# A change to a kernel

A Trainium2 kernel in raw Bass. Each change is traced through the code before it is run; then its result is given, and at the end why.

## The inputs

From the reference program:

~~~python
kernel_name = 'mk_decoder_preln_d1_seqx_r8_f8a738'
~~~

The reference program's inputs, by name, type and shape:

~~~text
x: float32 [16, 64, 256]
ctx_2048: float32 [16, 64, 256]
mask_BxS2_bk0: bool [16, 64]
L0_attn_Wq: float32 [256, 256]
L0_attn_bq: float32 [256]
L0_attn_Wk: float32 [256, 256]
L0_attn_bk: float32 [256]
L0_attn_Wv: float32 [256, 256]
L0_attn_bv: float32 [256]
L0_attn_Wo: float32 [256, 256]
L0_attn_bo: float32 [256]
L0_ffn_up_kernel: float32 [256, 1024]
L0_ffn_up_bias: float32 [1024]
L0_ffn_down_kernel: float32 [1024, 256]
L0_ffn_down_bias: float32 [256]
~~~

## The kernel

This version passes the check below. Parts that the changes do not touch are left out, as marked.

~~~python
from contextlib import ExitStack
import concourse.bass as bass
from concourse import mybir
F32 = mybir.dt.float32
F32R = mybir.dt.float32r
BF16 = mybir.dt.bfloat16
F16 = mybir.dt.float16
U32 = mybir.dt.uint32
U16 = mybir.dt.uint16
U8 = mybir.dt.uint8
ALU = mybir.AluOpType
ACT = mybir.ActivationFunctionType
AX_X = mybir.AxisListType.X
P = 128
B, S, E = 16, 64, 256
H = 16
D = E // H
F = 1024
TILES = B * S // P
HALF = TILES // 2
HT = HALF * P
EC = E // P
HC = P // D
ROWG = P // 2
HR = ROWG // D
UNITS = TILES * EC
FC = F // P
BLOCK = 32
KB = P // BLOCK
LN_EPS = 1e-5
ACT_SCALE = 1024.0
MASKED = -1e30
OTHER_ROW = -2e30
ROUNDER = 96.0
EXPONENT16 = 0x7F80
S_RING = 4
GT = 2
GROUPS = TILES // GT
GN = GT * P
GELU_RING = 4
H_RING = 5
LN1, LN2, LN3 = range(3)
NORM_ON_ACT = (LN2, LN3,)
UP, DOWN = range(2)
WQ, WK, WV, WO = range(4)
BQ, BK, BV = 0, EC, 2 * EC
BUP = 3 * EC
def stages():
    table = {}
    def add(name, at, engine, us, after=(), banks=(), read_by=None):
        read_by = [read_by] if isinstance(read_by, tuple) else list(read_by or [])
        table[(name, at)] = (engine, us, list(after), tuple(banks), read_by)
    def layer_norm(n, t, before):
        ring = XN_RING[n]
        add("stats", (n, t), "dve", 0.55, before)
        add("rstd", (n, t), "pool", 1.1 if n in NORM_ON_ACT else 0.85, [("stats", (n, t))])
        reused = [("turn", (n, t - len(ring)))] if t >= len(ring) else []
        add("norm", (n, t), "act" if n in NORM_ON_ACT else "dve", 0.28 if n in NORM_ON_ACT else 0.32, [("rstd", (n, t))] + reused)
        last = ("low", (t,)) if n == LN3 else ("turn_copy", (n, t))
        add("turn", (n, t), "pe", 0.22, [("norm", (n, t))], [ln_bank(n, t)], last)
        add("turn_copy", (n, t), "act", 0.27, [("turn", (n, t))])
        if n == LN3:
            add("low", (t,), "dve", 0.33, [("turn_copy", (n, t))])
    loads = (("load_x", (0,), 2.0), ("load_x", (1,), 0.4), ("load_x", (2,), 0.4), ("load_x", (3,), 0.4),
             ("load_v", (), 0.9), ("load_x", (HALF,), 1.5), ("load_biases", (), 0.1), ("load_qk", (), 1.5),
             ("load_alibi", (), 1.5), ("load_rows", (), 0.4), ("load_blocks", (), 3.0), ("load_weights", (), 3.0),
             ("load_row_biases", (), 0.8), ("load_o", (), 0.8), ("load_mask", (), 0.3), ("load_ctx", (), 6.0))
    before = []
    for name, at, us in loads:
        add(name, at, "dma", us, before)
        before = [(name, at)]
    keys = {}
    for h in range(2):
        tiles = range(h * HALF, (h + 1) * HALF)
        for t in tiles:
            layer_norm(LN1, t, [("load_x", (min(t, HALF),))])
            add("add_bo", (t,), "pool", 0.7, [("norm", (LN1, t)), ("load_row_biases", ())])
        turned = [("turn_copy", (LN1, t)) for t in tiles]
        for c in range(EC):
            add("q", (h, c), "pe", 1.77, turned + [("load_qk", ())], [qk_bank("q", h, c)], ("q_copy", (h, c)))
            add("q_copy", (h, c), "act", 0.6, [("q", (h, c)), ("qk_bias", ())])
            copies = [("k_copy", (h, c))] * (K_HEADS[h, c] > 0) + [("k_rest", (h, c))] * (K_HEADS[h, c] < HR)
            add("k", (h, c), "pe", 1.77, turned + [("load_qk", ())], [qk_bank("k", h, c)], ("k_flat", (h, c)))
            add("k_flat", (h, c), "act", 0.5, [("k", (h, c))] + (keys[0, c] if h else []))
            if K_HEADS[h, c] > 0:
                add("k_copy", (h, c), "act", 0.715 * K_HEADS[h, c], [("k_flat", (h, c)), ("qk_bias", ())])
            if K_HEADS[h, c] < HR:
                add("k_rest", (h, c), "dve", 0.46 * (HR - K_HEADS[h, c]), [("k_flat", (h, c)), ("qk_bias", ())])
            keys[h, c] = copies
        for pair in range(2):
            add("v", (h, pair), "pe", 1.9, turned[:2 * pair + 2] + [("load_v", ())], [v_bank(h, pair)],
                [("v_even", (h, pair)), ("v_odd", (h, pair))])
            add("v_even", (h, pair), "act", 0.49, [("v", (h, pair)), ("v2_zero", (h,))])
            add("v_odd", (h, pair), "dve", 0.6, [("v", (h, pair)), ("v2_zero", (h,))])
        add("v2_zero", (h,), ("pool", "dve")[h], 2.5)
    add("x_fill", (), "pool", 1.4)
    add("rows_copy", (), "act", 1.1, [("load_rows", ())])
    add("qk_bias", (), "dve", 0.4, [("load_biases", ())])
    for t in range(TILES):
        h = t // HALF
        add("scores", (t,), "pe", 1.02, [("q_copy", (h, c)) for c in range(EC)] + keys[h, 0] + keys[h, 1], [0, 1],
            [("add", (EC * t + r,)) for r in range(EC)])
    for u in range(UNITS):
        t, r = divmod(u, EC)
        h = t // HALF
        reused = [("prob_T", (u - S_RING,))] if u >= S_RING else [("rows_copy", ()), ("load_alibi", ())]
# ... lines 107 to 112 left out
        reused = [("attn_turn", (u - 2,))] if u >= 2 else []
        add("pv", (u,), "pe", 0.59, [("prob_copy", (u,)), ("v_even", (h, 1)), ("v_odd", (h, 1))] + reused, [4],
            ("normalise", (u,)))
        add("normalise", (u,), "dve", 0.45, [("pv", (u,))])
        add("attn_turn", (u,), "pe", 0.14, [("normalise", (u,))], [ATTN_BANK], ("attn_copy", (u,)))
        add("attn_copy", (u,), "act", 0.27, [("attn_turn", (u,))])
    for t in range(TILES):
        add("out_proj", (t,), "pe", 0.93, [("attn_copy", (EC * t + EC - 1,)), ("load_o", ())], [5], ("x1", (t,)))
        add("x1", (t,), "dve", 0.34, [("out_proj", (t,)), ("add_bo", (t,))])
        layer_norm(LN2, t, [("x1", (t,))])
        add("x_scores", (t,), "pe", 0.6, [("turn_copy", (LN2, t)), ("load_ctx", ()), ("x_table", ())], [7], ("x_exp", (t,)))
        add("x_max", (t,), "dve", 0.24, [("x_scores", (t,))])
        reused = [("x_prob_T", (t - 2,))] if t >= 2 else []
        add("x_exp", (t,), "act", 0.4, [("x_max", (t,))] + reused)
        add("x_prob_T", (t,), "pe", 0.12, [("x_exp", (t,))], [6], ("x_prob_copy", (t,)))
        add("x_prob_copy", (t,), "act", 0.18, [("x_prob_T", (t,)), ("valid", ())] + ([("x_read", (t - 2,))] if t >= 2 else []))
        add("x_scale", (t,), "dve", 0.1, [("x_exp", (t,))])
        add("x_read", (t,), "pe", 0.47, [("x_prob_copy", (t,))], [5], ("x2", (t,)))
        add("x2", (t,), "dve", 0.39, [("x_read", (t,)), ("x_scale", (t,))])
        layer_norm(LN3, t, [("x2", (t,))])
        add("add_down", (t,), "pool", 0.7, [("norm", (LN3, t))])
    add("x_table", (), "dve", 0.9, [("x_fill", ()), ("load_mask", ())])
    add("valid", (), "dve", 0.6, [("load_mask", ())])
    for m in (UP, DOWN):
        for j in range(4):
            add("amax", (m, j), "dve", 0.6, [("load_blocks", ()) if m == UP else ("reload", (0,))])
        add("binade", (m,), "dve", 0.42, [("amax", (m, 3))])
        parts = 2 if m == UP else 1
        for j in range(parts):
            add("scale_T", (m, j), "pe", 0.48, [("binade", (m,))], [6], ("scale_copy", (m, j)))
            add("scale_copy", (m, j), "act", 0.5, [("scale_T", (m, j))])
        for s in range(4):
# ... lines 145 to 148 left out
        reused = [("q_out", (UP, 1))] if m == DOWN else []
        add("q_cut", (m,), "dve", 1.15, [("load_weights", ()) if m == UP else ("reload", (1,))] + reused)
        add("q_inverse", (m,), "dve", 0.6, [("spread_copy", (4 * m + 3,))] + reused)
        before = [("q_cut", (m,)), ("q_inverse", (m,))]
        for name, us in (("q_divide", 1.13), ("q_exponent", 0.6), ("q_step", 0.6), ("q_add", 1.13), ("q_round", 1.13),
                         ("q_clip", 0.6)):
            add(name, (m,), "dve", us, before)
            before = [(name, (m,))]
        for j in range(2):
            add("q_out", (m, j), "dve", 0.6 if m == UP else 1.13, before)
    add("reload", (0,), "sp", 5.0, [("amax", (UP, 3))])
    add("reload", (1,), "sp", 5.0, [("q_cut", (UP,))])
    for g in range(GROUPS):
        tiles = range(g * GT, (g + 1) * GT)
        for f in range(FC):
            i = FC * g + f
            lows = [("low", (t,)) for t in tiles]
            add("up", (i,), "pe", 0.4, lows + [("q_out", (UP, 1))], [i % 2], ("gelu", (i,)))
            reused = [("split", (i - GELU_RING,))] if i >= GELU_RING else keys[1, 0] + keys[1, 1]
            reused += [("down", (i - H_RING,))] if i >= H_RING else []
            add("gelu", (i,), "act", 0.73, [("up", (i,))] + reused)
            add("split", (i,), "dve", 0.33, [("gelu", (i,))])
            banks = [2 + g % 2] if f == 0 else []
            add("down", (i,), "pe", 0.53, [("split", (i,)), ("q_out", (DOWN, 1))], banks, ("final", (tiles[-1],)))
        for t in tiles:
            add("final", (t,), "dve", 0.33, [("down", (FC * g + FC - 1,)), ("add_down", (t,))])
            add("store", (t,), "sp", 1.0, [("final", (t,))])
    return table
ACT_TABLE = {"exp": "exp", "x_exp": "exp", "gelu": "gelu"}
ACT_TABLE_US = 1.3
PE_WINDOW_US = 3.413
START_US = 1.1
PE_BUSY = 0.385
URGENCY = {
    "attn_turn": 278, "v_odd": 164, "quant": 142, "pv": 129, "load_o": 60, "normalise": 58, "spread": 55,
    "gelu": 51, "out_proj": 43, "x_table": 38, "load_rows": 37, "x_scale": 33, "split": 32, "v_even": 31,
    "load_x": 29, "load_row_biases": 28, "load_blocks": 28, "x1": 28, "scale_copy": 25, "x_scores": 22,
    "load_up": 21, "x_mask": 21, "load_qk": 20, "load_alibi": 20, "k_rest": 19, "spread_copy": 18, "v_own": 16,
    "final": 15, "stats": 14, "q_cut": 13, "max": 12, "q_round": 12, "v_move": 11, "v_copy": 9, "v_spread": 9,
    "amax": 8, "store": 8, "add_bo": 7, "load_vo": 6, "attn_copy": 6, "x_prob_copy": 5, "k": 5, "q": 5,
    "q_clip": 5, "x_prob_T": -5, "low": -5, "x_max": -5, "add_down": -7, "add": -9, "prob_copy": -9,
    "q_exponent": -9, "k_copy": -11, "k_flat": -12, "q_inverse": -13, "q_divide": -14, "load_weights": -14,
    "load_ctx": -16, "norm": -16, "q_out": -17, "x2": -19, "up": -19, "scores": -23, "q_add": -25,
    "binade": -27, "valid": -29, "qk_bias": -32, "scale_T": -34, "v2_zero": -35, "reload": -36, "x_fill": -37,
    "centre": -38, "rows_copy": -38, "rstd": -40, "load_biases": -41, "down": -42, "q_copy": -42,
    "load_mask": -43, "load_v": -45, "x_read": -47, "q_step": -48, "exp": -48, "x_exp": -60, "prob_T": -87,
    "turn": -87, "v": -142,
}
DRIFT = {
    "v2_zero": 48.0, "binade": 27.2, "k": 26.4, "load_x": 16.0, "reload": 12.8, "low": 12.4, "v_copy": 12.0,
    "x_prob_T": 10.0, "turn": 9.5, "spread_copy": 6.8, "add_bo": 6.8, "x_mask": 6.4, "out_proj": 6.4,
    "x_scale": 6.0, "max": 4.8, "pv": 4.0, "q_clip": 3.2, "v_spread": 3.2, "prob_T": 3.0, "attn_turn": 2.6,
    "up": 2.0, "q": 1.6, "prob_copy": 1.4, "scores": 1.2, "attn_copy": 1.2, "rstd": 0.6, "down": -0.2,
    "stats": -0.3, "split": -0.4, "x_exp": -0.8, "spread": -1.2, "scale_T": -2.1, "k_flat": -2.4, "x1": -2.4,
    "x_scores": -2.8, "q_add": -3.2, "normalise": -3.8, "centre": -4.0, "norm": -4.7, "add_down": -7.6,
    "turn_copy": -9.3, "v_even": -9.6, "scale_copy": -10.7, "final": -11.2, "v_odd": -13.6, "q_step": -16.0,
    "q_inverse": -20.8, "store": -23.2, "v_move": -24.0, "q_exponent": -99.2,
}
PATIENCE = {
    "dve": 0.1, "pe": 0.1, "pool": 0.04, "act": 0.0,
}
def schedule(hop=0.19, urgency=URGENCY, drift=DRIFT, patience=PATIENCE):
    table = stages()
    names = {}
    for name, at in table:
        line = (name, at[0]) if name in ("stats", "rstd", "norm", "turn", "turn_copy") else name
        if line in names:
            table[(name, at)][2].append(names[line])
        names[line] = (name, at)
    followers = {key: [] for key in table}
    for key, (_, _, after, _, _) in table.items():
        for other in after:
            followers[other].append(key)
    way = {}
    def way_from(key):
        if key not in way:
            way[key] = table[key][1] + hop + max((way_from(f) for f in followers[key]), default=0.0)
        return way[key]
    for key in reversed(list(table)):
        way_from(key)
    count = {}
    for name, at in table:
        way[name, at] += urgency.get(name, 0.0) + drift.get(name, 0.0) * count.get(name, 0)
        count[name] = count.get(name, 0) + 1
    ended, bank_reader, free_at = {}, {}, {}
    left = {key: len(after) for key, (_, _, after, _, _) in table.items()}
    ready = {key for key in table if not left[key]}
    order = []
    act_table = None
    pe_used = {}
    while ready:
        starts = {}
        for key in ready:
            engine, _, after, banks, _ = table[key]
            readers = [r for b in banks for r in bank_reader.get(b, [])]
            if all(r in ended for r in readers):
                starts[key] = max([free_at.get(engine, START_US)] + [ended[o] + hop for o in after + readers])
                if ACT_TABLE.get(key[0], act_table) != act_table:
                    starts[key] += ACT_TABLE_US
        first = min(starts, key=lambda k: (starts[k], -way[k], k))
        engine = table[first][0]
        limit = starts[first] + patience.get(engine, 0.06)
        key = max((k for k in starts if table[k][0] == engine and starts[k] <= limit), key=lambda k: (way[k], k))
        _, us, _, banks, read_by = table[key]
        act_table = ACT_TABLE.get(key[0], act_table)
        start = starts[key]
        if engine == "pe":
            window = int(start / PE_WINDOW_US)
            clock = 1.0 if pe_used.get(window - 1, 0.0) >= PE_BUSY * PE_WINDOW_US else 0.5
            here = min(us / clock, (window + 1) * PE_WINDOW_US - start) * clock
            pe_used[window] = pe_used.get(window, 0.0) + here
            if here < us:
                after_clock = 1.0 if pe_used[window] >= PE_BUSY * PE_WINDOW_US else 0.5
                pe_used[window + 1] = us - here
                us = here / clock + (us - here) / after_clock
            else:
                us /= clock
# ... lines 266 to 277 left out
def decoder_layer(nc, x, ctx, ctx_by_feature, ctx_mask, W_qk_T, W_vo_T, biases, row_biases, W_up, W_up_T,
                  W_down, W_down_T, ident_heads, alibi, block_of_row, out):
    order = schedule()
    with ExitStack() as stack:
        def sb(name, shape, dt=F32):
            return stack.enter_context(nc.sbuf_tensor(name, shape, dt))
        def sem(name):
            return stack.enter_context(nc.semaphore(name))
# ... lines 286 to 288 left out
        ident = const[:, 0:P]
# ... lines 290 to 300 left out
        x_mask = sb("x_mask", [S, TILES, P], BF16)
        x_own = sb("x_own", [S, P], BF16)
        valid = sb("valid", [P, TILES])
        stats = sb("stats", [P, 3, TILES, 6])
        mean_var = sb("mean_var", [P, 3, TILES, 2])
        var_eps = sb("var_eps", [P, 3, TILES])
        rstd = sb("rstd", [P, 3, TILES])
# ... lines 308 to 330 left out
        amax = sb("amax", [P, 2, 64])
        amax_floor = sb("amax_floor", [P, 2, 64])
        binade = sb("binade", [P, 2, 64])
        scale_T = sb("scale_T", [BLOCK, F + E], BF16)
# ... lines 335 to 339 left out
        k_flat = h_sb[:, :, :].rearrange("p (c r) n -> p c (r n)", c=EC)
        q_scale = sb("q_scale", [P, 2, 2 * F], BF16)
        q_x, q_code, q_big = [sb(f"q_{name}", [P, 2 * F], BF16) for name in ("x", "code", "big")]
        bank = [stack.enter_context(nc.psum_tensor(f"bank{i}", [P, 512], F32)) for i in range(8)]
        x_loaded = [sem(f"x_loaded{i}") for i in range(HALF + 1)]
        const_loaded = sem("const_loaded")
        qk_loaded, v_loaded, o_loaded = sem("qk_loaded"), sem("v_loaded"), sem("o_loaded")
# ... lines 347 to 374 left out
        v_ready, v_even_ready, v_odd_ready = sem("v_ready"), sem("v_even_ready"), sem("v_odd_ready")
# ... lines 376 to 401 left out
        def load_x_wait(eng, t):
            eng.wait_ge(x_loaded[min(t, HALF)], 16)
        def half_tokens(h, c):
            return xn_T[:, h * HALF:(h + 1) * HALF, c * P:(c + 1) * P]
        def v2_tiles(h, pair):
            first = h * B // 2 + 4 * pair
            return v2[:, first:first + 4, :, :, :]
        def v_tiles(h, pair):
            return bank[v_bank(h, pair)][:, :].rearrange("p (b g d) -> p b g d", b=4, d=D)
        def keys_copied(h, c):
            mine = [(k2_ready[c], sum(K_HEADS[i, c] > 0 for i in range(h + 1)))] if K_HEADS[h, c] > 0 else []
            rest = sum(K_HEADS[i, c] < HR for i in range(h + 1))
            return mine + ([(k2_rest_ready[c], rest)] if K_HEADS[h, c] < HR else [])
        @block.sync
        def _(sp):
            for t in range(HALF):
                sp.dma_start(x_sb[:, t, :], x_tiles[t]).then_inc(x_loaded[t], 16)
            sp.dma_start(x_sb[:, HALF:TILES, :], x_tiles[HALF:TILES].rearrange("t p e -> p t e")).then_inc(
                x_loaded[HALF], 16)
            sp.wait_ge(v_loaded, 16)
            sp.dma_start(alibi_sb[:, :, :], alibi).then_inc(alibi_loaded, 16)
            sp.dma_start(rows_f, block_of_row).then_inc(rows_loaded, 16)
            sp.dma_start(raw_T[:, :].rearrange("p (c k) -> p c k", c=FC),
                         W_up_T.rearrange("(c p) k -> p c k", p=P)).then_inc(raw_T_loaded[UP], 16)
            sp.dma_start(raw[:, :].rearrange("p (c n) -> p c n", c=EC),
                         W_up.rearrange("(c p) n -> p c n", p=P)).then_inc(raw_loaded[UP], 16)
            sp.dma_start(row_biases_all[:, :, :], row_biases.unsqueeze(0).broadcast_to([P, 2, E])).then_inc(
                bias_loaded, 16)
            sp.dma_start(w_T[:, WO, :, :], W_vo_T[1].rearrange("(i p) o -> p i o", p=P)).then_inc(o_loaded, 16)
            for b in range(2):
                sp.dma_start(mask_u8[b * S:(b + 1) * S, :, :],
                             ctx_mask.rearrange("(t b) s -> b t s", b=2)[b].unsqueeze(0).broadcast_to([S, TILES, S])
                             ).then_inc(mask_loaded, 16)
                sp.dma_start(mask_rows_u8[b * S // 2:b * S // 2 + 1, :, :],
                             ctx_mask.rearrange("(t b) s -> b t s", b=2)[b].unsqueeze(0)).then_inc(mask_loaded, 16)
            sp.dma_start(ctx_T[:, :, :, :], ctx_by_feature).then_inc(ctx_loaded, 16)
            sp.dma_start(ctx_sb[:, :, :], ctx.rearrange("(t b) s e -> (b s) t e", b=2)).then_inc(ctx_loaded, 16)
            for stage, at in order:
                if stage == "reload":
                    n, = at
                    if n == 0:
                        sp.wait_ge(amax_ready, 4)
                        sp.dma_start(raw_T[:, :].rearrange("p (c k) -> p c k", c=EC),
                                     W_down_T.rearrange("(c p) k -> p c k", p=P)).then_inc(raw_T_loaded[DOWN], 16)
                    if n == 1:
                        sp.wait_ge(q_cut_done, 1)
                        sp.dma_start(raw[:, :].rearrange("p (c n) -> p c n", c=FC),
                                     W_down.rearrange("(c p) n -> p c n", p=P)).then_inc(raw_loaded[DOWN], 16)
                if stage == "store":
                    t, = at
                    sp.wait_ge(final_ready, t + 1)
                    sp.dma_start(out_tiles[t], x_sb[:, t, :]).then_inc(stored, 16)
            sp.wait_ge(stored, 16 * TILES)
        @block.gpsimd
        def _(pool):
            pool.memset(minus_half[:, :], -0.5).then_inc(half_set, 1)
            def add_bo(t):
                pool.wait_ge(bias_loaded, 16)
                pool.wait_ge(xn_ready[LN1], t + 1)
                pool.tensor_tensor(x_sb[:, t, :], x_sb[:, t, :], bo_all[:, :], ALU.add).then_inc(bo_added, 1)
            pool.wait_ge(half_set, 1)
            steps = 0
            for stage, at in order:
                if stage == "rstd":
# ... lines 466 to 468 left out
                                       ALU.add).then_inc(pool_step, 1)
                    steps += 1
                    pool.wait_ge(pool_step, steps)
                    pool.tensor_tensor(rstd[:, n, t:t + 1], var_eps[:, n, t:t + 1], minus_half[:, :],
                                       ALU.pow).then_inc(rstd_ready[n], 1)
                    if n in NORM_ON_ACT:
                        pool.wait_ge(rstd_ready[n], t + 1)
                        pool.tensor_scalar(shift[:, n, t:t + 1], mean_var[:, n, t, 0:1], rstd[:, n, t:t + 1], -1.0,
                                           ALU.mult, ALU.mult).then_inc(shift_ready[n], 1)
                if stage == "v2_zero" and at[0] == 0:
                    pool.memset(v2[:, 0:B // 2, :, :, :], 0.0).then_inc(v2_zeroed[0], 1)
                    pool.wait_ge(v2_zeroed[0], 1)
                    for j in range(2):
                        pool.memset(v2[j * S:(j + 1) * S, 0:B // 2, :, j, D:D + 1], 1.0).then_inc(v2_ones_set[0], 1)
                        pool.wait_ge(v2_ones_set[0], j + 1)
                if stage == "x_fill":
                    pool.memset(x_mask[:, :, :], OTHER_ROW).then_inc(x_mask_filled, 1)
                    pool.memset(x_own[:, :], 0.0).then_inc(x_own_set, 1)
                    pool.wait_ge(x_own_set, 1)
# ... lines 488 to 505 left out
        def _(act):
            act.dma_start(const[:, :], ident_heads).then_inc(const_loaded, 16)
            act.dma_start(w_T[:, WV, :, :], W_vo_T[0].rearrange("(i p) o -> p i o", p=P)).then_inc(v_loaded, 16)
            act.dma_start(bias_cols[:, :], biases).then_inc(bias_cols_loaded, 16)
            act.dma_start(w_T[:, WQ:WK + 1, :, :], W_qk_T.rearrange("m (i p) o -> p m i o", p=P)).then_inc(qk_loaded, 16)
            for stage, at in order:
                if stage == "norm" and at[0] in NORM_ON_ACT:
# ... lines 513 to 518 left out
                    act.activation(xn[:, ring[t % len(ring)], :], x_sb[:, t, :], ACT.Identity,
                                   bias=shift[:, n, t:t + 1], scale=rstd[:, n, t:t + 1]).then_inc(xn_ready[n], 1)
                if stage == "turn_copy":
                    n, t = at
# ... lines 523 to 527 left out
                    else:
                        act.activation(xn_T[:, t, :], b[:, 0:E], ACT.Copy,
                                       scale=1.0 if n == LN1 else E ** -0.5).then_inc(xn_copied[n], 1)
                if stage == "q_copy":
                    h, c = at
# ... lines 533 to 536 left out
                if stage == "k_flat":
                    h, c = at
                    act.wait_ge(k_ready, EC * h + c + 1)
                    if h:
                        for copied, value in keys_copied(0, c):
                            act.wait_ge(copied, value)
                    act.activation(k_flat[:, c, :], bank[qk_bank("k", h, c)][:, :], ACT.Copy).then_inc(
                        k_flat_ready[c], 1)
                if stage == "k_copy":
# ... lines 546 to 553 left out
                if stage == "v_even":
                    h, pair = at
                    act.wait_ge(v2_zeroed[h], 1)
                    act.wait_ge(v_ready, 2 * h + pair + 1)
                    act.activation(v2_tiles(h, pair)[0:S, :, :, 0, 0:D], v_tiles(h, pair)[0:S], ACT.Copy).then_inc(
                        v_even_ready, 1)
                if stage == "rows_copy":
# ... lines 561 to 586 left out
                if stage == "x_prob_copy":
# ... lines 588 to 592 left out
                    act.activation(xp_T[:, t % 2, :], bank[6][:, 0:P], ACT.Identity,
                                   scale=valid[:, t:t + 1]).then_inc(x_probs_copied, 1)
                if stage == "scale_copy":
                    m, j = at
# ... lines 597 to 624 left out
        def _(dve):
            steps = [0]
            def step(instruction):
                steps[0] += 1
                instruction.then_inc(dve_step, 1)
                dve.wait_ge(dve_step, steps[0])
            def qk_bias():
                dve.wait_ge(bias_cols_loaded, 16)
                dve.wait_ge(const_loaded, 16)
                dve.tensor_scalar(bq_scaled[:, :], bias_cols[:, BQ:BQ + EC], D ** -0.5, None, ALU.mult).then_inc(qk_bias_ready, 1)
                for c in range(EC):
                    dve.tensor_scalar(bk_masked[:, c, :], head_mask, bias_cols[:, BK + c:BK + c + 1], None,
                                      ALU.mult).then_inc(qk_bias_ready, 1)
            for stage, at in order:
                if stage == "qk_bias":
                    qk_bias()
                if stage == "stats":
# ... lines 642 to 648 left out
                    step(dve.bn_stats(stats[:, n, t, :], x_sb[:, t, :]))
                    dve.bn_aggr(mean_var[:, n, t, :], stats[:, n, t, :]).then_inc(var_ready[n], 1)
                if stage == "norm" and at[0] not in NORM_ON_ACT:
                    n, t = at
# ... lines 653 to 656 left out
                    dve.tensor_scalar(xn[:, ring[t % len(ring)], :], x_sb[:, t, :], mean_var[:, n, t, 0:1],
                                      rstd[:, n, t:t + 1], ALU.subtract, ALU.mult).then_inc(xn_ready[n], 1)
                if stage == "low":
                    t, = at
# ... lines 661 to 664 left out
                if stage == "k_rest":
                    h, c = at
                    dve.wait_ge(qk_bias_ready, 1 + EC)
                    dve.wait_ge(k_flat_ready[c], h + 1)
                    for head in range(K_HEADS[at], HR):
                        last = dve.tensor_scalar(k2[:, c, head, h * HT:(h + 1) * HT], k_flat[:, c, :],
                                                 head_mask[:, head:head + 1], bk_masked[:, c, head:head + 1],
                                                 ALU.mult, ALU.add)
                    last.then_inc(k2_rest_ready[c], 1)
                if stage == "v2_zero" and at[0] == 1:
                    dve.memset(v2[:, B // 2:B, :, :, :], 0.0).then_inc(v2_zeroed[1], 1)
                    dve.wait_ge(v2_zeroed[1], 1)
                    for j in range(2):
                        dve.memset(v2[j * S:(j + 1) * S, B // 2:B, :, j, D:D + 1], 1.0).then_inc(v2_ones_set[1], 1)
                if stage == "v_odd":
                    h, pair = at
                    dve.wait_ge(v2_zeroed[h], 1)
                    dve.wait_ge(v_ready, 2 * h + pair + 1)
                    dve.tensor_copy(v2_tiles(h, pair)[S:P, :, :, 1, 0:D], v_tiles(h, pair)[S:P]).then_inc(v_odd_ready, 1)
                if stage == "add":
                    u, = at
# ... lines 686 to 692 left out
                if stage == "max":
                    u, = at
                    dve.wait_ge(scores_added, u + 1)
                    dve.tensor_reduce(s_max[:, u % S_RING, :],
                                      s_sb[:, u % S_RING, :].rearrange("p (h k) -> p h k", h=HC), AX_X,
                                      ALU.max).then_inc(max_ready, 1)
                if stage == "normalise":
                    u, = at
# ... lines 701 to 708 left out
                if stage == "x1":
                    t, = at
                    dve.wait_ge(bo_added, t + 1)
                    dve.wait_ge(out_proj_ready, t + 1)
                    dve.tensor_tensor(x_sb[:, t, :], bank[5][:, 0:E], x_sb[:, t, :], ALU.add).then_inc(x1_ready, 1)
                if stage == "x_table":
                    dve.wait_ge(mask_loaded, 64)
# ... lines 716 to 720 left out
                if stage == "valid":
                    dve.wait_ge(mask_loaded, 64)
                    dve.tensor_reduce(valid[:, :], mask_u8[:, :, :], AX_X, ALU.max).then_inc(valid_ready, 1)
                if stage == "x_max":
                    t, = at
# ... lines 726 to 774 left out
                if stage == "q_step":
                    m, = at
                    dve.wait_ge(q_exponent_ready, m + 1)
                    if m == DOWN:
                        dve.wait_ge(q_rounded, 1)
                    dve.tensor_scalar(q_big[:, :], q_code[:, :], 1.0, ROUNDER, ALU.max, ALU.mult).then_inc(
                        q_step_ready, 1)
                if stage == "q_add":
# ... lines 783 to 789 left out
                if stage == "q_clip":
                    m, = at
                    dve.wait_ge(q_rounded, m + 1)
                    dve.tensor_scalar(q_x[:, :], q_code[:, :], 6.0, -6.0, ALU.min, ALU.max).then_inc(q_clipped, 1)
                if stage == "q_out":
                    m, j = at
# ... lines 796 to 818 left out
        def _(pe):
            read_by = {}
            def claim(b, *readers_done):
                for reader_done, value in read_by.get(b, ()):
                    pe.wait_ge(reader_done, value)
                read_by[b] = readers_done
                return bank[b]
            pe.wait_ge(const_loaded, 16)
            for stage, at in order:
                if stage == "turn":
                    n, t = at
                    pe.wait_ge(xn_ready[n], t + 1)
                    dst = claim(ln_bank(n, t), ((xn_low_ready if n == LN3 else xn_copied[n]), t + 1))
                    ring = XN_RING[n]
                    for c in range(EC):
                        last = pe.transpose(dst[:, c * P:(c + 1) * P], xn[:, ring[t % len(ring)], c * P:(c + 1) * P],
                                            ident)
                    last.then_inc(xn_turned[n], 1)
                if stage in ("q", "k"):
                    h, c = at
                    m = WQ if stage == "q" else WK
                    pe.wait_ge(qk_loaded, 16)
                    pe.wait_ge(xn_copied[LN1], HALF * (h + 1))
                    if stage == "q":
                        dst = claim(qk_bank("q", h, c), (q_copied, EC * h + c + 1))
# ... lines 844 to 849 left out
                if stage == "v":
                    h, pair = at
                    pe.wait_ge(v_loaded, 16)
                    pe.wait_ge(xn_copied[LN1], HALF * h + 2 * pair + 2)
                    dst = claim(v_bank(h, pair), (v_even_ready, 2 * h + pair + 1), (v_odd_ready, 2 * h + pair + 1))
                    for n in range(4):
# ... lines 856 to 887 left out
                if stage == "pv":
                    u, = at
                    t, c = divmod(u, EC)
                    pe.wait_ge(v_odd_ready, 2 * (t // HALF + 1))
                    pe.wait_ge(v_even_ready, 2 * (t // HALF + 1))
                    pe.wait_ge(probs_copied, u + 1)
                    pe.wait_ge(v2_ones_set[t // HALF], 2)
                    dst = claim(4, (attn_ready, u + 1))
                    for g in range(4):
# ... lines 897 to 903 left out
                if stage == "attn_turn":
                    u, = at
                    pe.wait_ge(attn_ready, u + 1)
                    dst = claim(ATTN_BANK, (attn_copied, u + 1))
                    pe.transpose(dst[:, 0:P], attn[:, u % 2, :], ident).then_inc(attn_turned, 1)
                if stage == "out_proj":
                    t, = at
# ... lines 911 to 917 left out
                if stage == "x_scores":
                    t, = at
                    pe.wait_ge(xn_copied[LN2], t + 1)
                    pe.wait_ge(ctx_loaded, 32)
                    pe.wait_ge(x_mask_ready, 2)
                    pe.wait_ge(x_own_set, 3)
                    dst = claim(7, (x_exp_ready, t + 1))
                    for c in range(EC):
                        pe.matmul(dst[:, 0:P], xn_T[:, t, c * P:(c + 1) * P], ctx_T[:, t, c, :],
                                  start=(c == 0), stop=False)
                    pe.matmul(dst[:, 0:P], x_own[:, :], x_mask[:, t, :], start=False, stop=True).then_inc(
                        x_scores_ready, 1)
                if stage == "x_prob_T":
                    t, = at
                    pe.wait_ge(x_exp_ready, t + 1)
                    dst = claim(6, (x_probs_copied, t + 1))
                    pe.transpose(dst[:, 0:P], xs_sb[:, t % 2, :], ident).then_inc(x_probs_turned, 1)
                if stage == "x_read":
                    t, = at
# ... lines 937 to 950 left out
                if stage == "spread":
                    m, s = divmod(at[0], 4)
                    pe.wait_ge(rows_ready, 1)
                    pe.wait_ge(scale_copied, 3 if m == DOWN else 2)
                    dst = claim(7, (scale_ready, 4 * m + s + 1))
                    if m == UP:
# ... lines 957 to 994 left out
ATTN_BANK = 4
XN_RING = {LN1: (0, 1), LN2: (2, 3), LN3: (4, 5)}
K_HEADS = {(0, 0): 2, (0, 1): 2, (1, 0): 2, (1, 1): 2}
def ln_bank(n, t):
    if n == LN1:
        return t if t < HALF else 6
    return 6
def qk_bank(kind, h, c):
    if h == 0:
        return (0 if kind == "q" else 2) + c
    return 5 if kind == "q" else 7
def v_bank(h, pair):
    return 5 if h == 1 or pair == 0 else 7
def laid_out(inputs):
# ... lines 1009 to 1026 left out
def constants():
# ... lines 1028 to 1037 left out
    alibi = np.tile(bias.transpose(1, 0, 2).reshape(S, EC, HC * S).astype(np.float32), (2, 1, 1))
# ... lines 1039 to 1041 left out
def kernel(**inputs):
# ... lines 1043 to 1048 left out
    for name, a in {**laid_out(inputs), **constants()}.items():
        a = _np.ascontiguousarray(a)
        arrays[f"in_{name}_dram"] = a
        args.append(nc.dram_tensor(f"in_{name}_dram", a.shape, _mybir.dt.from_np(a.dtype), kind="ExternalInput").ap())
    out = nc.dram_tensor("out_0_dram", (B, S, E), _mybir.dt.float32, kind="ExternalOutput").ap()
# ... lines 1054 to 1057 left out
~~~

## The check

Each version is built for the chip and then run in the instruction-level simulator with its race detector on. The run must end, and the outputs must be finite and agree with the reference within bounds. A version can fail by a data race, a semaphore race, a deadlock, NaN or inf, wrong values, a read of memory that it has not written, or a refusal by the build. The simulator fills memory that was never written with NaN and refuses most reads of bytes that still belong to an earlier tile.

## Change 1, to the kernel above

~~~diff
--- before.py
+++ after.py
@@ -38,6 +38,7 @@
 GROUPS = TILES // GT
 GN = GT * P
 GELU_RING = 4
+WARM = 12
 H_RING = 5
 LN1, LN2, LN3 = range(3)
 NORM_ON_ACT = (LN2, LN3,)
@@ -52,23 +53,28 @@
         table[(name, at)] = (engine, us, list(after), tuple(banks), read_by)
     def layer_norm(n, t, before):
         ring = XN_RING[n]
-        add("stats", (n, t), "dve", 0.55, before)
-        add("rstd", (n, t), "pool", 1.1 if n in NORM_ON_ACT else 0.85, [("stats", (n, t))])
+        add("stats", (n, t), "dve", 0.55, before + ([("v2_zero2", ())] if n == LN1 else []))
+        add("rstd", (n, t), "pool", 1.18 if n in NORM_ON_ACT else 0.85, [("stats", (n, t))])
         reused = [("turn", (n, t - len(ring)))] if t >= len(ring) else []
-        add("norm", (n, t), "act" if n in NORM_ON_ACT else "dve", 0.28 if n in NORM_ON_ACT else 0.32, [("rstd", (n, t))] + reused)
+        add("norm", (n, t), "act" if n in NORM_ON_ACT else "dve", 0.49 if n in NORM_ON_ACT else 0.32, [("rstd", (n, t))] + reused)
         last = ("low", (t,)) if n == LN3 else ("turn_copy", (n, t))
         add("turn", (n, t), "pe", 0.22, [("norm", (n, t))], [ln_bank(n, t)], last)
         add("turn_copy", (n, t), "act", 0.27, [("turn", (n, t))])
         if n == LN3:
             add("low", (t,), "dve", 0.33, [("turn_copy", (n, t))])
-    loads = (("load_x", (0,), 2.0), ("load_x", (1,), 0.4), ("load_x", (2,), 0.4), ("load_x", (3,), 0.4),
-             ("load_v", (), 0.9), ("load_x", (HALF,), 1.5), ("load_biases", (), 0.1), ("load_qk", (), 1.5),
-             ("load_alibi", (), 1.5), ("load_rows", (), 0.4), ("load_blocks", (), 3.0), ("load_weights", (), 3.0),
-             ("load_row_biases", (), 0.8), ("load_o", (), 0.8), ("load_mask", (), 0.3), ("load_ctx", (), 6.0))
+    loads = (("load_x", (0,), 2.0), ("load_x", (1,), 0.2), ("load_x", (2,), 0.2), ("load_x", (3,), 0.2),
+             ("load_v", (), 0.8), ("load_x", (HALF,), 1.4), ("load_biases", (), 0.1), ("load_qk", (), 1.3),
+             ("load_alibi", (), 2.3), ("load_rows", (), 0.2), ("load_blocks", (), 2.8), ("load_weights", (), 2.8),
+             ("load_row_biases", (), 0.6), ("load_o", (), 0.6), ("load_mask", (), 0.1), ("load_ctx", (), 5.8))
     before = []
     for name, at, us in loads:
         add(name, at, "dma", us, before)
         before = [(name, at)]
+    add("load_ident", (), "dma3", 2.4)
+    for n in range(WARM):
+        add("warm", (n,), "pe", 0.22, [("load_ident", ())])
+    add("v2_zero", (), "pool", 2.5)
+    add("v2_zero2", (), "dve", 1.6)
     keys = {}
     for h in range(2):
         tiles = range(h * HALF, (h + 1) * HALF)
@@ -90,9 +96,8 @@
         for pair in range(2):
             add("v", (h, pair), "pe", 1.9, turned[:2 * pair + 2] + [("load_v", ())], [v_bank(h, pair)],
                 [("v_even", (h, pair)), ("v_odd", (h, pair))])
-            add("v_even", (h, pair), "act", 0.49, [("v", (h, pair)), ("v2_zero", (h,))])
-            add("v_odd", (h, pair), "dve", 0.6, [("v", (h, pair)), ("v2_zero", (h,))])
-        add("v2_zero", (h,), ("pool", "dve")[h], 2.5)
+            add("v_even", (h, pair), "act", 0.49, [("v", (h, pair)), (("v2_zero", "v2_zero2")[h], ())])
+            add("v_odd", (h, pair), "dve", 0.6, [("v", (h, pair)), (("v2_zero", "v2_zero2")[h], ())])
     add("x_fill", (), "pool", 1.4)
     add("rows_copy", (), "act", 1.1, [("load_rows", ())])
     add("qk_bias", (), "dve", 0.4, [("load_biases", ())])
@@ -120,18 +125,18 @@
         add("out_proj", (t,), "pe", 0.93, [("attn_copy", (EC * t + EC - 1,)), ("load_o", ())], [5], ("x1", (t,)))
         add("x1", (t,), "dve", 0.34, [("out_proj", (t,)), ("add_bo", (t,))])
         layer_norm(LN2, t, [("x1", (t,))])
-        add("x_scores", (t,), "pe", 0.6, [("turn_copy", (LN2, t)), ("load_ctx", ()), ("x_table", ())], [7], ("x_exp", (t,)))
-        add("x_max", (t,), "dve", 0.24, [("x_scores", (t,))])
+        add("x_scores", (t,), "pe", 0.73, [("turn_copy", (LN2, t)), ("load_ctx", ()), ("x_table", ())], [7], ("x_exp", (t,)))
+        add("x_max", (t,), "dve", 0.21, [("x_scores", (t,))])
         reused = [("x_prob_T", (t - 2,))] if t >= 2 else []
-        add("x_exp", (t,), "act", 0.4, [("x_max", (t,))] + reused)
+        add("x_exp", (t,), "act", 0.36, [("x_max", (t,))] + reused)
         add("x_prob_T", (t,), "pe", 0.12, [("x_exp", (t,))], [6], ("x_prob_copy", (t,)))
-        add("x_prob_copy", (t,), "act", 0.18, [("x_prob_T", (t,)), ("valid", ())] + ([("x_read", (t - 2,))] if t >= 2 else []))
+        add("x_prob_copy", (t,), "act", 0.28, [("x_prob_T", (t,)), ("valid", ())] + ([("x_read", (t - 2,))] if t >= 2 else []))
         add("x_scale", (t,), "dve", 0.1, [("x_exp", (t,))])
-        add("x_read", (t,), "pe", 0.47, [("x_prob_copy", (t,))], [5], ("x2", (t,)))
+        add("x_read", (t,), "pe", 0.5, [("x_prob_copy", (t,))], [5], ("x2", (t,)))
         add("x2", (t,), "dve", 0.39, [("x_read", (t,)), ("x_scale", (t,))])
         layer_norm(LN3, t, [("x2", (t,))])
         add("add_down", (t,), "pool", 0.7, [("norm", (LN3, t))])
-    add("x_table", (), "dve", 0.9, [("x_fill", ()), ("load_mask", ())])
+    add("x_table", (), "dve", 1.3, [("x_fill", ()), ("load_mask", ())])
     add("valid", (), "dve", 0.6, [("load_mask", ())])
     for m in (UP, DOWN):
         for j in range(4):
@@ -163,19 +168,22 @@
         for f in range(FC):
             i = FC * g + f
             lows = [("low", (t,)) for t in tiles]
-            add("up", (i,), "pe", 0.4, lows + [("q_out", (UP, 1))], [i % 2], ("gelu", (i,)))
+            add("up", (i,), "pe", 0.37, lows + [("q_out", (UP, 1))], [i % 2], ("gelu", (i,)))
             reused = [("split", (i - GELU_RING,))] if i >= GELU_RING else keys[1, 0] + keys[1, 1]
             reused += [("down", (i - H_RING,))] if i >= H_RING else []
             add("gelu", (i,), "act", 0.73, [("up", (i,))] + reused)
             add("split", (i,), "dve", 0.33, [("gelu", (i,))])
             banks = [2 + g % 2] if f == 0 else []
-            add("down", (i,), "pe", 0.53, [("split", (i,)), ("q_out", (DOWN, 1))], banks, ("final", (tiles[-1],)))
+            add("down", (i,), "pe", 0.56, [("split", (i,)), ("q_out", (DOWN, 1))], banks, ("final", (tiles[-1],)))
         for t in tiles:
             add("final", (t,), "dve", 0.33, [("down", (FC * g + FC - 1,)), ("add_down", (t,))])
             add("store", (t,), "sp", 1.0, [("final", (t,))])
     return table
 ACT_TABLE = {"exp": "exp", "x_exp": "exp", "gelu": "gelu"}
 ACT_TABLE_US = 1.3
+STREAMS = ("centre", "add_bo", "add_down", "v2_zero", "x_fill", "max", "round")
+TWO_PORT = ("norm", "k_rest", "binade", "q_cut", "q_inverse", "q_exponent", "q_step", "q_clip", "x_table")
+STRETCH = 1.1
 PE_WINDOW_US = 3.413
 START_US = 1.1
 PE_BUSY = 0.385
@@ -236,6 +244,7 @@
     order = []
     act_table = None
     pe_used = {}
+    streaming = 0.0
     while ready:
         starts = {}
         for key in ready:
@@ -252,6 +261,10 @@
         _, us, _, banks, read_by = table[key]
         act_table = ACT_TABLE.get(key[0], act_table)
         start = starts[key]
+        if engine == "dve" and key[0] in TWO_PORT and streaming > start:
+            us += min(STRETCH * us, 0.6 * (streaming - start))
+        if engine == "pool" and key[0] in STREAMS:
+            streaming = start + us
         if engine == "pe":
             window = int(start / PE_WINDOW_US)
             clock = 1.0 if pe_used.get(window - 1, 0.0) >= PE_BUSY * PE_WINDOW_US else 0.5
@@ -418,7 +431,7 @@
                 sp.dma_start(x_sb[:, t, :], x_tiles[t]).then_inc(x_loaded[t], 16)
             sp.dma_start(x_sb[:, HALF:TILES, :], x_tiles[HALF:TILES].rearrange("t p e -> p t e")).then_inc(
                 x_loaded[HALF], 16)
-            sp.wait_ge(v_loaded, 16)
+            sp.wait_ge(qk_loaded, 16)
             sp.dma_start(alibi_sb[:, :, :], alibi).then_inc(alibi_loaded, 16)
             sp.dma_start(rows_f, block_of_row).then_inc(rows_loaded, 16)
             sp.dma_start(raw_T[:, :].rearrange("p (c k) -> p c k", c=FC),
@@ -475,7 +488,7 @@
                         pool.wait_ge(rstd_ready[n], t + 1)
                         pool.tensor_scalar(shift[:, n, t:t + 1], mean_var[:, n, t, 0:1], rstd[:, n, t:t + 1], -1.0,
                                            ALU.mult, ALU.mult).then_inc(shift_ready[n], 1)
-                if stage == "v2_zero" and at[0] == 0:
+                if stage == "v2_zero":
                     pool.memset(v2[:, 0:B // 2, :, :, :], 0.0).then_inc(v2_zeroed[0], 1)
                     pool.wait_ge(v2_zeroed[0], 1)
                     for j in range(2):
@@ -671,7 +684,7 @@
                                                  head_mask[:, head:head + 1], bk_masked[:, c, head:head + 1],
                                                  ALU.mult, ALU.add)
                     last.then_inc(k2_rest_ready[c], 1)
-                if stage == "v2_zero" and at[0] == 1:
+                if stage == "v2_zero2":
                     dve.memset(v2[:, B // 2:B, :, :, :], 0.0).then_inc(v2_zeroed[1], 1)
                     dve.wait_ge(v2_zeroed[1], 1)
                     for j in range(2):
@@ -825,6 +838,9 @@
                 return bank[b]
             pe.wait_ge(const_loaded, 16)
             for stage, at in order:
+                if stage == "warm":
+                    for i in range(2):
+                        pe.transpose(bank[7][:, i * P:(i + 1) * P], ident, ident)
                 if stage == "turn":
                     n, t = at
                     pe.wait_ge(xn_ready[n], t + 1)
~~~

### Trace

1. The diff, hunk by hunk.
- `WARM = 12`: a new constant.
- `stages`: LN1 `stats` gains a predecessor `("v2_zero2", ())`. Several costs change.
- `loads`: new costs. `load_ident` is added on "dma3", along with twelve `warm` entries on "pe" with `banks=()`. `v2_zero` and `v2_zero2` become separate stages with `at = ()`.
- `v_even`, `v_odd`: predecessors renamed to match.
- x_scores to x_read, x_table, up, down: costs only.
- `STREAMS`, `TWO_PORT`, `STRETCH`, `streaming`: cost model only.
- sync: `sp.wait_ge(v_loaded, 16)` becomes `sp.wait_ge(qk_loaded, 16)`.
- pool and dve: the conditions for the v2 memsets are renamed.
- PE: `warm` issues two transposes of `ident` into `bank[7][:, 0:256]`, with no claim and no semaphore.

2. Could the cost changes break order on an engine? Every engine walks the same `order`. A lower or higher cost permutes it, while stages with the same name (for `stats`, `rstd`, `norm`, `turn` and `turn_copy`, the same name and `n`) stay in sequence through `names[line]`. Counters such as `v_ready` and `xn_ready[n]` rely on that sequence. It is kept, because the chaining code is unchanged and `warm` and `v2_zero` each form their own line.

3. Does the new predecessor of `stats` create a cycle? `v2_zero2` has no predecessor and runs on DVE, as does `stats`. `order` therefore places the memset first in DVE's stream and no wait is needed. No cycle arises.

4. Are the renamed stages still emitted? Pool tests `stage == "v2_zero"` and clears `v2[:, 0:B // 2]`, then `v2_zeroed[0]` goes to 1 and `v2_ones_set[0]` to 2. DVE tests `"v2_zero2"` and does `v2[:, B // 2:B]` with `v2_zeroed[1]` and `v2_ones_set[1]`. `at` is now an empty tuple and neither branch indexes it. In `stages`, `("v2_zero", "v2_zero2")[h], ()` names keys that exist. Consumers still wait on `v2_zeroed[h]` and `pv` on `v2_ones_set[...] >= 2`. Both halves are initialised as before.

5. Does the sync wait hang? `qk_loaded` gets its only printed increment of 16 from ACT's fourth DMA, issued ahead of ACT's stage loop and behind no printed wait. SP therefore proceeds past it. Did the old wait on `v_loaded` protect any buffer? The next DMAs write `alibi_sb`, `rows_f`, `raw_T` and `raw`. The wait reads as pacing, and PE waits for `v_loaded` itself in `v`. The allocation lines are partly left out, so an aliasing of these buffers cannot be examined, but `v_loaded` covers only `w_T[:, WV]`.

6. Are the warm operands legal and written? `pe.wait_ge(const_loaded, 16)` precedes the loop, so `ident = const[:, 0:P]` is present. The form `pe.transpose(dst, in, ident)` into an F32 bank is used by `turn` with the same `ident`. Columns 0:128 and 128:256 lie inside one 2 KiB bank.

7. Who else uses bank 7? `v` (0,1) through `v_bank`, `k` for h = 1, `spread` and `x_scores`. Warm skips `claim`, so a warm issued after any of those, while ACT or DVE reads the bank, would collide. The Trainium skill's PSUM page says two engines on one bank and quadrant together raise an error. A warm issued before them is harmless: that skill's TensorE page says MATMULs start and complete in program order, and a transpose is a MATMUL. The question is whether `order` puts all twelve warms ahead of the first other user of bank 7.

8. Scheduling by hand. `load_ident` ends at 1.1 + 2.4 = 3.5, so warm 0 starts at 3.69. The line chain adds a 0.19 hop, and at half clock each takes 0.44, a pitch of 0.63. Warms 0 to 4 run to about 6.65. On pool, `v2_zero` ends at 3.6, `x_fill` probably follows to 5.0, then the rstds come at 1.04 pitch. Turns 0 to 3 become ready near 6.55, 7.59, 8.63 and 9.67.

9. Can `v` slip into a hop gap? Yes: the gap is 0.19 and PE patience 0.1. `v` (0,0) is ready near 8.7, but its urgency is -142, so warms and turns outrank it when startable together. Turns fill the gaps until about 10.4, by which time roughly ten warms are done. Then `v` (0,0) may take a gap, in bank 5, where warms do no harm.

10. Can `v` (0,1) come before the last two warms? It chains after `v` (0,0) and needs turn copy 3. When `v` (0,0) ends near 12.5, q and k of half 0 are startable with far larger `way` and run to about 19.6. Turns 4 and 5 are waiting by then, with drift 9.5 per turn lifting them above `v`. A turn, a warm, the next turn in the gap and the last warm all outrank `v` (0,1). On this estimate the warms finish first, with only one or two at stake.

11. Could `spread` take bank 7 first? `load_blocks` ends near 14.7 on the model. Four amax at 0.79 pitch, binade, scale_T and scale_copy follow, on a DVE already busy with LN1 and k_rest, so spread falls near or beyond 20.5. That is close to the last warm but later. Lines 266 to 277 of `schedule` are left out, so the exact order cannot be confirmed.

12. Does warm leave bad state for `v` (0,1)? Its `claim` finds `read_by` empty and no engine reads the warm output. The start flags of the `v` matmuls lie in left-out lines; warm leaves bank 7 with finite data, as any earlier user would.

13. Weighing. Waits, counters and initialisation all close. The riskiest new access is the unclaimed write to bank 7; what closes it is the early readiness of `warm` and the -142 urgency of `v`. If that estimate fails, a PSUM race comes first. The forecast is a pass, with that race as the main alternative.

Verdict before the run: it passes the check (chance of passing: 66 in 100).

### Result

The version failed with a data race.

~~~text
PsumBankConflict: PSUM bank conflict (core 0): DVE READ(bank7) and the earlier PE WRITE(bank7) both use PSUM bank 7, partitions 64-95, and nothing orders them: the earlier instruction is PE instruction #84 and engine DVE is only synchronized with PE instructions through #72.
Prior Instruction I-1576 :  PE Matmult out=[dt.float32@bank7_set+128:[[512, 128], [1, 128]]] in=[dt.float32@const_set:[[132, 128], [1, 128]], dt.float32@const_set:[[132, 128], [1, 128]]] start_tensor_calc=True stop_tensor_calc=True is_transpose=True tile_size=(128, 128) tile_position=(0, 0) 
Current Instruction I-946 : DVE TensorCopy wait:S[v_ready]>=2 out=[dt.float32@v2_set+279633:[[4352, 64], [34, 32], [1, 16]]] in=[dt.float32@bank7_set+32768:[[512, 64], [1, 512]]]  update:S[v_odd_ready]++1
~~~

## Trying a fix

Step 7 found the hazard, an unclaimed warm behind a reader of `bank[7]`; step 10's order failed. PE #84, a second warm transpose, lies beyond #72, all that `v_ready` >= 2 covers, while `v_odd` reads. Warm needs bank 7's claim, and the same constraint in `schedule`.

~~~diff
--- before.py
+++ after.py
@@ -73,5 +73,5 @@
     add("load_ident", (), "dma3", 2.4)
     for n in range(WARM):
-        add("warm", (n,), "pe", 0.22, [("load_ident", ())])
+        add("warm", (n,), "pe", 0.22, [("load_ident", ())], [7])
     add("v2_zero", (), "pool", 2.5)
     add("v2_zero2", (), "dve", 1.6)
@@ -840,6 +840,7 @@
             for stage, at in order:
                 if stage == "warm":
+                    dst = claim(7)
                     for i in range(2):
-                        pe.transpose(bank[7][:, i * P:(i + 1) * P], ident, ident)
+                        pe.transpose(dst[:, i * P:(i + 1) * P], ident, ident)
                 if stage == "turn":
                     n, t = at
~~~

A warm placed after `v` (0,1) now waits for `v_even_ready` and `v_odd_ready` to reach 2, and the next claimant follows it in PE order. Declaring bank 7 lets `schedule` place both readers before that warm, so the added waits should not form a cycle. The main risks are the left-out handling of `bank_reader` with an empty reader list, and another fault in the shifted order. Both look smaller than the fault cured. Chance of passing: 86 in 100.

The patched version passed the check.

The run confirms that claiming bank 7 and declaring it in the warm entry removes the conflict with no deadlock; the patched version was not run on a chip. It cures the fault and keeps all twelve warms, but a warm placed behind a reader of the bank now waits for it. The forecast's point about `schedule` rests on left-out `bank_reader` lines, and neither hunk was tested alone. No other printed place needs the same mend.

## Why change 1 failed

The Trainium skill's PSUM page gives the rule: two engines must not access one bank and quadrant at once, so a wait has to order them. Before the change, the printed bank 7 writers went through `claim`. On a chip, overlapping accesses raise an error, and colliding readers mostly get wrong data. A warm behind `v` also overwrites columns 0 to 255, possibly before `v_odd` reads them.

The trace in hindsight. Step 7 asked the right question; step 10 closed it wrongly with "On this estimate the warms finish first". `urgency` and `drift` hold no `warm` key and no stage follows a warm except the next one, so its `way` is at most 12 × (0.22 + 0.19) = 4.92, and 0.41 for the last. Even where such a score outranks that of `v`, `schedule` compares scores only among stages of the engine that start within its patience of the earliest one. A startable `v` (0,1) can therefore go ahead of a warm that is still waiting out its hop.

Step 9 had already seen that the 0.19 hop exceeds the PE patience of 0.1, so other work can enter between warms. That alone shows the order to be an estimate, with no `claim` behind it in the failing version.

Step 12 is false as well: it says "no engine reads the warm output", but with a warm behind `v` (0,1), `v_odd` reads all 512 columns of the bank, the warm's 0 to 255 among them. Step 13 then ranked the race only as the alternative, although step 7 had noted that warm skips `claim`. Its "what closes it is the early readiness of `warm` and the -142 urgency of `v`" is false, since a warm was issued after `v` (0,1) all the same. The patched version no longer depends on that estimate for safety.

To carry over. When a dummy PE write is added to a PSUM bank that other stages use, check that a claim or a semaphore orders it against each read or write of that bank, in the same quadrants, by another engine. A list scheduler's priority estimate is not such an order.
